# A change to a kernel

A Trainium2 kernel in Tile for eight cores. Each change is traced through the code before it is run; then its result is given, and at the end why.

## The inputs

From the reference program:

~~~python
kernel_name = 'mk_seq_preln_d1_jaxref_r8_7dd5a8'
~~~

The reference program's inputs, by name, type and shape, before any split over the cores:

~~~text
L0_attn_x: bfloat16 [8, 512, 128]
L0_attn_A: bfloat16 [128, 128]
L0_attn_B: bfloat16 [128, 128]
L0_attn_C: bfloat16 [128, 128]
L0_attn_gamma: bfloat16 [128]
L0_attn_beta: bfloat16 [128]
L0_ffn_Wqkv: bfloat16 [6, 128, 3072]
L0_ffn_q_scale: bfloat16 [6, 64]
L0_ffn_k_scale: bfloat16 [6, 64]
L0_ffn_Wo: bfloat16 [6, 1024, 128]
L0_ffn_ln_g: bfloat16 [6, 128]
L0_ffn_ln_b: bfloat16 [6, 128]
L0_ffn_W1: bfloat16 [6, 128, 682]
L0_ffn_b1: bfloat16 [6, 682]
L0_ffn_W2: bfloat16 [6, 341, 128]
L0_ffn_b2: bfloat16 [6, 128]
~~~

## The kernel

This version passes the check below.

~~~python
import ml_dtypes
import numpy as np
from concourse import mybir
from concourse.bass_isa import ReduceOp
F32 = mybir.dt.float32
BF = mybir.dt.bfloat16
I32 = mybir.dt.int32
ALU = mybir.AluOpType
ACT = mybir.ActivationFunctionType
AX = mybir.AxisListType
DEPTH = 6
S = 512
NB = 2
T = S // NB
DI = 341
CH = [(0, 128), (128, 128), (256, 85)]
EPS = 1e-5
W = 16
J = 4
NH = W // J + 1
SCL = 2.0 ** 24
TINY = 2.0 ** -63
RMAX = 1e12 * 2.0 ** -12
OFF = 40.0
DS, VS, RS, YS = 2.0 ** -70, 2.0 ** -80, 2.0 ** 70, 2.0 ** -60
PRI = 600
NLE = "natural_log_exp_and_others"
def input_shard_spec():
    return {"L0_attn_x": (("core_a", "core_b", "hbm"), None, None)}
def _consts():
    p = np.arange(128)
    ident = np.eye(128)
    cen = np.eye(128) - 1.0 / 128
    avg = np.full((128, 128), 1.0 / 128)
    m32 = np.arange(32)
    ssel = (p[:, None] // 32 == m32[None, :] // 8).astype(float)
    rsel = np.concatenate([p[:, None] == 32 * g + 8 * (p[None, :] // 32) for g in range(4)], 1).astype(float)
    ones = np.ones((128, 64))
    k = p[:, None] % 64
    q = np.arange(96)[None, :]
    mask = np.where((q - k >= 0) & (q - k <= 32), OFF, -1e30)
    mask = np.tile(mask[:, None, :], (1, 2, 1)).reshape(128, 192)
    drop = np.eye(128)
    drop[127] = -1
    drop[:, 127] = 0
    id64 = (k == np.arange(64)[None, :]).astype(float)
    parts = [("ident", ident), ("cen", cen), ("avg", avg), ("ssel", ssel), ("rsel", rsel), ("ones", ones), ("dens", ones * DS), ("id64", id64), ("mask", mask), ("drop", drop)]
    off = {}
    n = 0
    for name, v in parts:
        off[name] = (n, v.shape[1])
        n += v.shape[1]
    return np.concatenate([v for _, v in parts], 1).astype(ml_dtypes.bfloat16), off
def _rope():
    half = np.arange(0, 64, 2, dtype=np.float64)
    inv = 1.0 / 10000.0 ** (half / 64)
    t = np.arange(S, dtype=np.float64)
    fr = t[None, :] * inv[:, None]
    base = (half + 0.4 * 64) / (1.4 * 64)
    scale = base[:, None] ** ((t[None, :] - S // 2) / 16.0)
    c, s = np.cos(fr), np.sin(fr)
    nrm = 2.0 ** 12
    tab = np.concatenate([8 * nrm * c * scale, 8 * nrm * s * scale, nrm * c / scale, nrm * s / scale], 0)
    sign = np.where((np.arange(128) // 32) % 2 == 1, -1.0, 1.0)[:, None]
    return np.concatenate([tab, sign], 1).astype(np.float32)
def kernel(tc, ins, outs):
    nc = tc.nc
    PE, DV, AC, PL, SP = nc.tensor, nc.vector, nc.scalar, nc.gpsimd, nc.sync
    cst_np, off = _consts()
    cst_d = nc.inline_tensor(cst_np, name="cstb")
    rope_d = nc.inline_tensor(_rope(), name="ropetab")
    tab_d = nc.dram_tensor("tab_d", [DEPTH, 4, 32, 2, S], BF)
    x_in = ins["L0_attn_x"]
    with tc.sbuf_pool(name="k1", bufs=1) as kp, tc.sbuf_pool(name="w2", bufs=2) as wp:
        def C(n):
            o, w = off[n]
            return cst[:, o:o + w]
        cst = kp.tile([128, cst_np.shape[1]], BF, name="cst")
        xT = kp.tile([128, S], BF, name="xT")
        xnp = kp.tile([128, W + S], BF, name="xnp")
        abcT = kp.tile([128, 3, 128], BF, name="abcT")
        vcol = kp.tile([128, 20], F32, name="vcol")
        lnb_bf = kp.tile([128, 6], BF, name="lnb_bf")
        epst = kp.tile([128, 2], F32, name="epst")
        last = kp.tile([6, DEPTH, 128], BF, name="last")
        b1r = kp.tile([6, 2 * DI], BF, name="b1r")
        H = [kp.tile([128, J, S // J], BF, name=f"h{b}") for b in range(NH)]
        rope = kp.tile([128, S + 1], F32, name="rope")
        qksc = kp.tile([128, DEPTH, 2], F32, name="qksc")
        flag = kp.tile([1, 1], I32, name="flag")
        cnt = kp.tile([128, 1 + NB], F32, name="cnt")
        tot = kp.tile([128, 1], F32, name="tot")
        good = kp.tile([128, 1], BF, name="good")
        idn = C("ident")
        ready = {}
        def tables(l, pool):
            tb = pool.tile([128, 2, S], BF, name=f"tb{l}")
            for t in range(2):
                PL.tensor_scalar(out=tb[:, t, :], in0=rope[:, 0:S], scalar1=qksc[:, l, t:t + 1], scalar2=None, op0=ALU.mult)
            SP.dma_start(tab_d[l].rearrange("a f t s -> (a f) t s"), tb[:])
        def fetch(l):
            wl = wp.tile([128, 3072], BF, name="wqkv")
            SP.dma_start(wl[:], ins["L0_ffn_Wqkv"][l])
            w1l = wp.tile([128, 2 * DI], BF, name="w1")
            SP.dma_start(w1l[:], ins["L0_ffn_W1"][l])
            wol = wp.tile([128, 8, 128], BF, name="wo")
            wov = ins["L0_ffn_Wo"][l].rearrange("(j u p e f) d -> u p e f j d", j=4, u=2, p=2, e=2)
            for u in range(2):
                for p in range(2):
                    m = 32 * (2 * p + u)
                    for e in range(2):
                        SP.dma_start(wol[m:m + 32, e::2, :], wov[u, p, e])
            w2l = wp.tile([128, 3, 128], BF, name="w2")
            PL.memset(w2l[64:128, 2, :], 0.0)
            SP.dma_start(w2l[:, 0:2, :], ins["L0_ffn_W2"][l, 0:256].rearrange("(a p) d -> p a d", p=128))
            SP.dma_start(w2l[0:85, 2, :], ins["L0_ffn_W2"][l, 256:341])
            tabs = wp.tile([128, 4, 2, S], BF, name="tabs")
            for i in range(4):
                SP.dma_start(tabs[32 * i:32 * i + 32], tab_d[l].rearrange("a f t s -> f a t s"))
            return wl, tabs, w1l, wol, w2l
        def prep(l, got, proj):
            wl, tabs, w1l, wol, w2l = got
            wqk = wp.tile([128, 2, 4, 2, 128], BF, name="wqk")
            for qk in (1, 0):
                for t in range(2):
                    PL.tensor_copy(
                        wqk[:, qk, :, t, :].rearrange("p j (i f) -> p j i f", i=4),
                        wl[:, 1024 * qk:1024 * qk + 1024].rearrange("p (j i t f) -> p j i t f", j=4, i=4, t=2)[:, :, :, t, :])
            fold = wp.tile([128, 128], BF, name="fold")
            PL.tensor_scalar(out=fold[:], in0=C("drop"), scalar1=vcol[:, 2 + l:3 + l], scalar2=None, op0=ALU.mult)
            PL.tensor_copy(fold[:, 127:128], lnb_bf[:, l:l + 1])
            w1g = wp.tile([128, 2, 384], BF, name="w1g")
            PL.memset(w1g[:, :, DI:384], 0.0)
            for half in range(2):
                pb1 = proj()
                PE.matmul(pb1[:, 0:DI], lhsT=last[:, l, :], rhs=b1r[:, half * DI:half * DI + DI], start=True, stop=False)
                PE.matmul(pb1[:, 0:DI], lhsT=fold[:], rhs=w1l[:, half * DI:half * DI + DI], start=False, stop=True)
                DV.tensor_copy(w1g[:, half, 0:DI], pb1[:, 0:DI])
            return wl, tabs, wol, w2l, wqk, w1g
        def layers(hsrc, exact, every):
            with (
                tc.sbuf_pool(name="w1p", bufs=1) as w1p,
                tc.sbuf_pool(name="xp", bufs=2) as xp,
                tc.sbuf_pool(name="rp", bufs=1 if exact else 2) as rp,
                tc.psum_pool(name="pb", bufs=1) as pbig,
                tc.psum_pool(name="pp", bufs=2) as pproj,
            ):
                def big(nm):
                    return pbig.tile([128, 2, 512], F32, name=nm)
                def ff():
                    return big("dp")[:, 0]
                def proj():
                    return pproj.tile([128, 512], F32, name="pj")
                def rstd_of(pc, n, pv):
                    sq = rp.tile([128, n], BF, name=f"lnsq{n}")
                    AC.activation(sq[:], pc, ACT.Square)
                    PE.matmul(pv, lhsT=C("avg"), rhs=sq[:], start=True, stop=True)
                    rs = rp.tile([128, n], F32, name=f"lnrs{n}")
                    AC.activation(rs[:], pv, ACT.Ln, bias=epst[:, 0:1])
                    AC.activation(rs[:], rs[:], ACT.Exp, scale=-0.5)
                    return rs
                if exact:
                    every = [w1p.tile([128, 9, T], BF, name=f"again{b}") for b in range(NB)]
                x1 = w1p.tile([128, S], F32, name="x1")
                XN = [w1p.tile([128, T], BF, name=f"xn{b}") for b in range(NB)]
                for b in range(NB):
                    PL.memset(XN[b][96:128, :], 1.0)
                Xv = [xp.tile([128, T], F32, name=f"xnew{b}") for b in range(NB)]
                for b in range(NB):
                    cols = slice(b * T, b * T + T)
                    pc = proj()
                    PE.matmul(pc[:, 0:T].rearrange("p (k j) -> p k j", j=J), lhsT=abcT[:, 2, :], rhs=hsrc[:, b * (T // J):(b + 1) * (T // J), :], start=True, stop=False)
                    PE.matmul(pc[:, 0:T], lhsT=C("cen"), rhs=xnp[:, W + b * T:W + b * T + T], start=False, stop=True)
                    rs = rstd_of(pc[:, 0:T], T, pc[:, T:2 * T])
                    tmp = rp.tile([128, T], F32, name="tmp0")
                    x1b = rp.tile([128, T], BF, name="x1b")
                    DV.tensor_tensor(out=tmp[:], in0=pc[:, 0:T], in1=rs[:], op=ALU.mult)
                    DV.tensor_scalar(out=tmp[:], in0=tmp[:], scalar1=vcol[:, 0:1], scalar2=vcol[:, 1:2], op0=ALU.mult, op1=ALU.add)
                    DV.tensor_tensor(out=x1b[:], in0=tmp[:], in1=xT[:, cols], op=ALU.add)
                    PL.tensor_tensor(out=x1[:, cols], in0=tmp[:], in1=xT[:, cols], op=ALU.add)
                    pc = proj()
                    PE.matmul(pc[:, 0:T], lhsT=C("cen"), rhs=x1b[:], start=True, stop=True)
                    rs = rstd_of(pc[:, 0:T], T, pc[:, T:2 * T])
                    DV.tensor_tensor(out=Xv[b][:], in0=pc[:, 0:T], in1=rs[:], op=ALU.mult)
                def shifted(b, src, before, nm):
                    t = xp.tile([128, T + 1], BF, name=f"{nm}{b}")
                    if b == 0:
                        PL.memset(t[64:128, 0:1], 0.0)
                    else:
                        DV.tensor_copy(t[64:128, 0:1], before[64:128, T - 1:T])
                    DV.tensor_copy(t[64:128, 1:T + 1], src[64:128, :])
                    AC.activation(t[0:64, 0:T], src[0:64, :], ACT.Copy)
                    return t
                def load_w(l):
                    return ready.pop(l, None) or prep(l, fetch(l), proj)
                WLS = {}
                RES = [[None] * NB for _ in range(DEPTH + 1)]
                MID = [[None] * NB for _ in range(DEPTH)]
                RES[0] = Xv
                rots = {}
                vals = {}
                def front(l, b):
                    wl, tabs, wol, w2l, wqk, w1g = WLS[l]
                    t0 = b * T
                    X = RES[l]
                    with tc.high_priority(offset=PRI):
                        xs = shifted(b, X[b], X[b - 1] if b else None, "xsa")
                    rots[l, b, "xs"] = xs
                    parts = {}
                    rs = []
                    for sg in range(2):
                        sqs = {}
                        for qk in (1, 0):
                            sb = rp.tile([128, 2, 2, T], BF, name=f"qsb{qk}{sg}")
                            sq = rp.tile([128, 2, 2, T], BF, name=f"qsq{qk}")
                            for jj in range(2):
                                pj = proj()
                                for t in range(2):
                                    PE.matmul(pj[:, t * T:t * T + T], lhsT=wqk[:, qk, 2 * sg + jj, t, :], rhs=xs[:, 0:T], start=True, stop=True)
                                AC.activation(sb[:, jj].rearrange("p t c -> p (t c)"), pj[:], ACT.Copy)
                                (PL if qk else DV).tensor_tensor(out=sq[:, jj], in0=sb[:, jj], in1=sb[:, jj], op=ALU.mult)
                            parts[sg, qk], sqs[qk] = sb, sq
                        pss = proj()
                        for t in range(2):
                            for qk in (1, 0):
                                for jj in range(2):
                                    m = 32 * (2 * qk + jj)
                                    PE.matmul(pss[m:m + 32, 0:T], lhsT=C("ssel"), rhs=sqs[qk][:, jj, t, :], start=(t == 0), stop=(t == 1),
                                              skip_group_check=True, tile_position=(0, m))
                        lr = rp.tile([128, T], F32, name="lr")
                        AC.activation(lr[:], pss[:, 0:T], ACT.Ln, scale=SCL, bias=epst[:, 1:2])
                        r = rp.tile([128, T], BF, name="r")
                        AC.activation(r[:], lr[:], ACT.Exp, scale=-0.5)
                        DV.tensor_scalar(out=r[:], in0=r[:], scalar1=RMAX, scalar2=None, op0=ALU.min)
                        rs.append(r)
                    values(l, b)
                    for sg in range(2):
                        pr = big("dd").rearrange("p a (j c) -> p (a j) c", j=2)
                        for qk in (1, 0):
                            for jj in range(2):
                                g = 2 * qk + jj
                                PE.matmul(pr[:, g], lhsT=C("rsel")[:, 128 * g:128 * g + 128], rhs=rs[sg][:], start=True, stop=True)
                        for qk in (1, 0):
                            sb = parts[sg, qk]
                            t1 = rp.tile([128, 2, 2, T], BF, name="t1")
                            t2 = rp.tile([128, 2, 2, T], BF, name="t2")
                            o = (rp if qk else w1p).tile([128, 2, 2, T], BF, name=f"rot{qk}{b}{sg}")
                            DV.tensor_tensor(out=t1[:], in0=sb[:], in1=tabs[:, 2 * qk, :, t0:t0 + T][:, None].to_broadcast([128, 2, 2, T]), op=ALU.mult)
                            (PL if sg else DV).tensor_tensor(out=t2[:], in0=sb[:], in1=tabs[:, 2 * qk + 1, :, t0:t0 + T][:, None].to_broadcast([128, 2, 2, T]), op=ALU.mult)
                            DV.tensor_tensor(out=t1[:], in0=t1[:], in1=t2[:, :, ::-1, :], op=ALU.add)
                            DV.tensor_tensor(out=o[:], in0=t1[:], in1=pr[:, 2 * qk:2 * qk + 2][:, :, None].to_broadcast([128, 2, 2, T]), op=ALU.mult)
                            rots[l, b, sg, qk] = o
                def values(l, b):
                    wl, tabs, wol, w2l, wqk, w1g = WLS[l]
                    xs = rots[l, b, "xs"]
                    wv = wl[:, 2048:3072].rearrange("c (j e d) -> c j e d", j=4, e=4)
                    vals[l, b] = []
                    for g in range(T // 64):
                        pv = proj()
                        for h in range(2):
                            PE.matmul(pv[64 * h:64 * h + 64, :].rearrange("k (j u d) -> k j u d", j=4, u=2),
                                      lhsT=xs[:, 64 * g:64 * g + 64],
                                      rhs=wv[:, :, 0::3, :] if h == 0 else wv[:, :, 1:3, :],
                                      start=True, stop=True)
                        v = rp.tile([128, 8, 64], BF, name=f"v{b}{g}")
                        AC.activation(v[:].rearrange("p a d -> p (a d)"), pv[:], ACT.Copy, scale=1.0 if exact else VS)
                        vals[l, b].append(v)
                def scores(l, b, sg):
                    NG = T // 64
                    q, k = rots[l, b, sg, 0], rots[l, b, sg, 1]
                    pieces = [(k, vals[l, b][g], g, 64 * g, 0, min(96, T - 64 * g)) for g in range(NG)]
                    tiles = [pieces[0:2], pieces[2:4]]
                    if b > 0:
                        tiles[0] = [(rots[l, b - 1, sg, 1], vals[l, b - 1][-1], NG - 1, 0, 64, 32)] + tiles[0]
                    pts = []
                    raw = []
                    if exact:
                        mx = w1p.tile([128, 2, 2, T], F32, name="mx")
                        DV.memset(mx[:], -3e38)
                    for ti, tl in enumerate(tiles):
                        sp = big("sp")
                        co = 0
                        places = []
                        for pi, (kt, v, kg, q0, m0, n) in enumerate(tl):
                            for u in range(2):
                                for h in range(2):
                                    PE.matmul(sp[64 * h:64 * h + 64, u, co:co + 2 * n].rearrange("p (j q) -> p j q", j=2),
                                              lhsT=C("id64")[64 * u:64 * u + 64, :],
                                              rhs=C("mask").rearrange("p (j q) -> p j q", j=2)[64 * u:64 * u + 64, :, m0:m0 + n],
                                              start=(pi == 0), stop=False, skip_group_check=True, tile_position=(64 * u, 64 * h))
                            places.append((kt, v, kg, q0, co, n))
                            co += 2 * n
                        for (kt, v, kg, q0, c, n) in places:
                            for j in range(2):
                                for t in range(2):
                                    for i in range(4):
                                        u = i // 2
                                        h = (i % 2) ^ u
                                        PE.matmul(sp[64 * h:64 * h + 64, u, c + j * n:c + j * n + n],
                                                  lhsT=kt[32 * i:32 * i + 32, j, t, 64 * kg:64 * kg + 64],
                                                  rhs=q[32 * i:32 * i + 32, j, t, q0:q0 + n],
                                                  start=False, stop=(t == 1), skip_group_check=True,
                                                  tile_position=(32 * i, 64 * h))
                        pt = rp.tile([128, 2, 448], BF, name=f"pt{ti}{sg}")
                        if exact:
                            sf = w1p.tile([128, 2, 448], F32, name=f"sf{ti}")
                            DV.memset(sf[:], -3e38)
                            DV.tensor_copy(sf[:, :, 0:co], sp[:, :, 0:co])
                            sm = w1p.tile([128, 2, 448], F32, name="sm")
                            sr = w1p.tile([128, 2, 448], F32, name="sr")
                            DV.memset(sm[:], -3e38)
                            DV.tensor_copy(sm[64:128, :, 0:co], sf[64:128, :, 0:co])
                            PL.partition_all_reduce(sr[:].rearrange("p u c -> p (u c)"), sm[:].rearrange("p u c -> p (u c)"), 128, ReduceOp.max)
                            PL.partition_all_reduce(sr[0:64].rearrange("p u c -> p (u c)"), sf[0:64].rearrange("p u c -> p (u c)"), 64, ReduceOp.max)
                            for (kt, v, kg, q0, c, n) in places:
                                DV.tensor_tensor(out=mx[:, :, :, q0:q0 + n], in0=mx[:, :, :, q0:q0 + n],
                                                 in1=sr[:, :, c:c + 2 * n].rearrange("p u (j q) -> p u j q", j=2), op=ALU.max)
                            raw.append((sf, pt, places))
                        else:
                            AC.activation(pt[:, :, 0:co], sp[:, :, 0:co], ACT.Exp)
                        for (kt, v, kg, q0, c, n) in places:
                            pts.append((pt, v, q0, c, n))
                    for sf, pt, places in raw:
                        for (kt, v, kg, q0, c, n) in places:
                            for u in range(2):
                                sv = sf[:, u, c:c + 2 * n].rearrange("p (j q) -> p j q", j=2)
                                DV.tensor_tensor(out=sv, in0=sv, in1=mx[:, u, :, q0:q0 + n], op=ALU.subtract)
                                AC.activation(pt[:, u, c:c + 2 * n], sf[:, u, c:c + 2 * n], ACT.Exp)
                    return pts
                def weighted(sg, pts, ot):
                    order = [(pi, jj, u, p) for pi in range(len(pts)) for jj in range(2) for u in range(2) for p in range(2)]
                    dn = big("dd")[:, 0]
                    po = big("dp")
                    def add(o, lhs, pi, jj, u, p):
                        pt, v, q0, c, n = pts[pi]
                        h, m = p ^ u, 32 * (2 * p + u)
                        PE.matmul(o[m:m + 32, jj * T + q0:jj * T + q0 + n], lhsT=lhs[64 * h:64 * h + 64],
                                  rhs=pt[64 * h:64 * h + 64, u, c + jj * n:c + jj * n + n],
                                  start=(pi == 0 and jj == 0), stop=True, skip_group_check=True, tile_position=(64 * h, m))
                    for pi, jj, u, p in order:
                        add(dn, C("ones" if exact else "dens")[:, 0:32], pi, jj, u, p)
                    AC.activation(dn, dn, ACT.Ln)
                    rc = rp.tile([128, 2 * T], BF, name="rc")
                    AC.activation(rc[:], dn, ACT.Exp, scale=-1.0)
                    for e in range(2):
                        for pi, jj, u, p in order:
                            add(po[:, e], pts[pi][1][:, 2 * (2 * sg + jj) + u, 32 * e:32 * e + 32], pi, jj, u, p)
                    DV.scalar_tensor_tensor(out=ot[:, sg].rearrange("p e j t -> p e (j t)"), in0=rc[:, None, :].to_broadcast([128, 2, 2 * T]),
                                            scalar=1.0 if exact else RS, in1=po[:], op0=ALU.mult, op1=ALU.mult)
                def back(l, b):
                    ot = w1p.tile([128, 2, 2, 2, T], BF, name=f"ot{b}")
                    p0 = scores(l, b, 0)
                    weighted(0, p0, ot)
                    p1 = scores(l, b, 1)
                    weighted(1, p1, ot)
                    with tc.high_priority(offset=PRI):
                        wol = WLS[l][2]
                        py = ff()
                        for a in range(8):
                            j, u = a // 2, a % 2
                            PE.matmul(py[:, 0:T], lhsT=wol[:, a, :], rhs=ot[:, j // 2, u, j % 2, :], start=(a == 0), stop=(a == 7))
                        Xm = xp.tile([128, T], F32, name=f"xm{b}")
                        DV.scalar_tensor_tensor(out=Xm[:], in0=py[:, 0:T], scalar=1.0 if exact else YS, in1=RES[l][b][:], op0=ALU.mult, op1=ALU.add)
                        MID[l][b] = Xm
                def ffn(l, b):
                    wl, tabs, wol, w2l, wqk, w1g = WLS[l]
                    Xm = MID[l]
                    with tc.high_priority(offset=PRI):
                        xs = shifted(b, Xm[b], Xm[b - 1] if b else None, "xsf")
                        pc = ff()
                        PE.matmul(pc[:, 0:T], lhsT=C("cen"), rhs=xs[:, 0:T], start=True, stop=True)
                        rs = rstd_of(pc[:, 0:T], T, pc[:, T:2 * T])
                        xn = XN[b]
                        DV.tensor_tensor(out=xn[0:127], in0=pc[0:127, 0:T], in1=rs[0:127], op=ALU.mult)
                        hh = rp.tile([128, 3 * T], BF, name="hh")
                        ge = rp.tile([128, 3 * T], BF, name="ge")
                        def up(o, half, ci):
                            PE.matmul(o, lhsT=w1g[:, half, 128 * ci:128 * ci + 128], rhs=xn[:], start=True, stop=True)
                        g = big("dp").rearrange("p a c -> p (a c)")
                        for ci in range(3):
                            up(g[:, ci * T:ci * T + T], 1, ci)
                        up(g[:, 3 * T:], 0, 2)
                        AC.activation(ge[:], g[:, 0:3 * T], ACT.Gelu)
                        ld = AC.preload_act_table_set(NLE)
                        tc.keep_in_program_order(ld)
                        for ci in range(2):
                            up(g[:, ci * T:ci * T + T], 0, ci)
                        DV.tensor_tensor(out=hh[:, 0:2 * T], in0=g[:, 0:2 * T], in1=ge[:, 0:2 * T], op=ALU.mult)
                        DV.tensor_tensor(out=hh[:, 2 * T:], in0=g[:, 3 * T:], in1=ge[:, 2 * T:], op=ALU.mult)
                        py = ff()
                        for ci in range(3):
                            PE.matmul(py[:, 0:T], lhsT=w2l[:, ci, :], rhs=hh[:, ci * T:ci * T + T], start=(ci == 0), stop=(ci == 2))
                        Xn = xp.tile([128, T], F32, name=f"xnew{b}")
                        DV.scalar_tensor_tensor(out=Xn[:], in0=py[:, 0:T], scalar=vcol[:, 14 + l:15 + l], in1=Xm[b][:], op0=ALU.add, op1=ALU.add)
                    RES[l + 1][b] = Xn
                def finish(b):
                    xo = rp.tile([128, T], BF, name="xo")
                    DV.tensor_tensor(out=xo[:], in0=RES[DEPTH][b][:], in1=x1[:, b * T:b * T + T], op=ALU.add)
                    ps = proj()
                    for m in range(2):
                        PE.matmul(ps[:, m * 128:m * 128 + 128], lhsT=xo[:, m::2], rhs=idn, start=True, stop=True)
                    mine = every[b][:, 8, :]
                    AC.activation(mine[:, 0:T], ps[:, 0:T], ACT.Copy)
                    if not exact:
                        fin = rp.tile([128, T], BF, name="fin")
                        DV.tensor_scalar(out=fin[:], in0=xo[:], scalar1=0.0, scalar2=0.0, op0=ALU.mult, op1=ALU.is_equal)
                        DV.tensor_reduce(out=cnt[:, 1 + b:2 + b], in_=fin[:], axis=AX.X, op=ALU.add)
                        if b == NB - 1:
                            DV.tensor_copy(mine[:, T:T + 1 + NB], cnt[:])
                    n = every[b].shape[2]
                    with tc.collective(replica_groups=[list(range(8))], shared_outs=[every[b][:, 0:8, :]], sems=1) as cc:
                        (recv,) = cc.sems
                        cc.remote_dma_broadcast_einops(every[b][:, 0:8, :], mine, remote_sem=recv, repeat="R p f -> S p R f")
                        cc.wait_inc(recv, 16, acquire=[every[b][:, 0:8, :]])
                    SP.dma_start(outs[0].rearrange("r (b p m) d -> b p r (m d)", b=NB, m=2)[b], every[b][:, 0:8, 0:T])
                WLS[0] = load_w(0)
                if exact:
                    for l in range(DEPTH):
                        if l:
                            WLS[l] = load_w(l)
                        for b in range(NB):
                            for task in (front, back, ffn):
                                task(l, b)
                    for b in range(NB):
                        finish(b)
                else:
                    for l in range(DEPTH + 1):
                        for task, dl, b in ((front, 0, 0), (ffn, 1, 1), (back, 0, 0), (front, 0, 1), (ffn, 0, 0), (back, 0, 1)):
                            if 0 <= l - dl < DEPTH:
                                task(l - dl, b)
                                if task is ffn and l - dl == DEPTH - 1:
                                    finish(b)
                            if task is front and b == 1 and l + 1 < DEPTH:
                                WLS[l + 1] = load_w(l + 1)
        with (
            tc.sbuf_pool(name="s1", bufs=1) as sp1,
            tc.psum_pool(name="ps0", bufs=4) as pone0,
        ):
            def one():
                return pone0.tile([128, 512], F32, name="one0")
            xt = sp1.tile([128, 4, 128], BF, name="xt")
            AC.preload_act_table_set(NLE)
            SP.dma_start(xt[:], x_in[0].rearrange("(p m) d -> p m d", m=4))
            AC.dma_start(cst[:, 0:384], cst_d[:, 0:384])
            abc = sp1.tile([128, 3, 128], BF, name="abc")
            for i, n in enumerate("BAC"):
                AC.dma_start(abc[:, "ABC".index(n), :], ins["L0_attn_" + n][:, :])
            AC.dma_start(cst[:, 384:], cst_d[:, 384:])
            qk12 = sp1.tile([12, 2, 2, 32], BF, name="qk12")
            for i, n in enumerate("qk"):
                SP.dma_start(qk12[:, i], ins[f"L0_ffn_{n}_scale"].rearrange("l (t f) -> (l t) f", t=2)[:, None, :].to_broadcast([12, 2, 32]))
            SP.dma_start(rope[:], rope_d[:, :])
            vec = sp1.tile([20, 128], BF, name="vec")
            SP.dma_start(vec[0:1, :], ins["L0_attn_gamma"][None, :])
            SP.dma_start(vec[1:2, :], ins["L0_attn_beta"][None, :])
            SP.dma_start(vec[2:8, :], ins["L0_ffn_ln_g"][:, :])
            SP.dma_start(vec[8:14, :], ins["L0_ffn_ln_b"][:, :])
            SP.dma_start(vec[14:20, :], ins["L0_ffn_b2"][:, :])
            SP.dma_start(b1r[:], ins["L0_ffn_b1"][:, :])
            DV.memset(epst[:, 0:1], EPS)
            DV.memset(epst[:, 1:2], TINY)
            DV.memset(xnp[:, 0:W], 0.0)
            DV.memset(last[:], 0.0)
            DV.tensor_copy(last[:, :, 127], idn[0:6, 0:6])
            ps = one()
            for m in range(4):
                PE.matmul(ps[:, m * 128:m * 128 + 128], lhsT=xt[:, m, :], rhs=idn, start=True, stop=True)
            DV.tensor_copy(xT[:].rearrange("f (p m) -> f m p", m=4), ps[:].rearrange("f (m p) -> f m p", m=4))
            pc = one()
            PE.matmul(pc[:], lhsT=C("cen"), rhs=xT[:], start=True, stop=True)
            sq = sp1.tile([128, S], BF, name="sq0")
            AC.activation(sq[:], pc[:], ACT.Square)
            pv = one()
            PE.matmul(pv[:], lhsT=C("avg"), rhs=sq[:], start=True, stop=True)
            rs = sp1.tile([128, S], F32, name="rs0")
            AC.activation(rs[:], pv[:], ACT.Ln, bias=epst[:, 0:1])
            AC.activation(rs[:], rs[:], ACT.Exp, scale=-0.5)
            DV.tensor_tensor(out=xnp[:, W:], in0=pc[:], in1=rs[:], op=ALU.mult)
            ps = one()
            PE.matmul(ps[:, 0:128], lhsT=abc[:, 0, :], rhs=idn, start=True, stop=True)
            PE.matmul(ps[:, 128:256], lhsT=abc[:, 1, :], rhs=idn, start=True, stop=True)
            PE.matmul(ps[:, 256:384], lhsT=abc[:, 2, :], rhs=C("cen"), start=True, stop=True)
            DV.tensor_copy(abcT[:].rearrange("p a b -> p (a b)"), ps[:, 0:384])
            ps = one()
            PE.matmul(ps[:, 0:20], lhsT=vec[0:20, :], rhs=idn[0:20, 0:20], start=True, stop=True)
            DV.tensor_copy(vcol[:], ps[:, 0:20])
            DV.tensor_copy(lnb_bf[:], vcol[:, 8:14])
            ps = one()
            PE.matmul(ps[:, 0:12], lhsT=qk12[:].rearrange("k q d f -> k (q d f)"), rhs=idn[0:12, 0:12], start=True, stop=True)
            DV.tensor_copy(qksc[:].rearrange("p a b -> p (a b)"), ps[:, 0:12])
            DV.tensor_tensor(out=qksc[:, :, 1], in0=qksc[:, :, 1], in1=rope[:, S:S + 1].to_broadcast([128, DEPTH]), op=ALU.mult)
            tables(0, sp1)
            got = fetch(0)
            prev = None
            N = S // J
            for b in range(NH):
                ph = one()
                PE.matmul(ph[:].rearrange("p (j k) -> p j k", j=J), lhsT=abcT[:, 1, :],
                          rhs=xnp[:, J * b:J * b + S].rearrange("p (k j) -> p j k", j=J),
                          start=True, stop=False, skip_group_check=True)
                for j in range(J):
                    sl = ph[:, j * N:j * N + N]
                    if prev is not None:
                        PE.matmul(sl, lhsT=abcT[:, 0, :], rhs=prev, start=False, stop=True, skip_group_check=True)
                    AC.activation(H[b][:, j, :], sl, ACT.Tanh)
                    prev = H[b][:, j, :]
            ld = AC.preload_act_table_set(NLE)
            tc.keep_in_program_order(ld)
            ready[0] = prep(0, got, one)
            for l in range(1, DEPTH):
                tables(l, sp1)
            df = sp1.tile([128, N - 1], F32, name="df")
            DV.tensor_tensor(out=df[:], in0=H[-2][:, J - 1, 1:N], in1=H[-1][:, J - 1, 0:N - 1], op=ALU.subtract)
            DV.tensor_tensor(out=df[:], in0=df[:], in1=df[:], op=ALU.mult)
            DV.tensor_scalar(out=df[:], in0=df[:], scalar1=2.0 ** -14, scalar2=None, op0=ALU.is_le)
            DV.tensor_reduce(out=cnt[:, 0:1], in_=df[:], axis=AX.X, op=ALU.add)
        every = [kp.tile([128, 9, T + 4 * b], BF, name=f"every{b}") for b in range(NB)]
        DV.memset(every[1][:, 8, T + 1 + NB:], 0.0)
        layers(H[-1][:].rearrange("p j k -> p k j"), False, every)
        with tc.psum_pool(name="pf", bufs=1) as pf:
            ps = pf.tile([1, 1], F32, name="pfin")
            DV.tensor_reduce(out=tot[:], in_=every[1][:, 0:8, T:T + 1 + NB], axis=AX.XY, op=ALU.add)
            DV.tensor_scalar(out=good[:], in0=tot[:], scalar1=float(8 * (S // J - 1 + S)), scalar2=None, op0=ALU.is_equal)
            PE.matmul(ps[:], lhsT=C("ones")[:, 0:1], rhs=good[:], start=True, stop=True)
            DV.tensor_scalar(out=flag[:], in0=ps[:], scalar1=128.0, scalar2=None, op0=ALU.not_equal)
        bad = nc.values_load(flag[0:1, 0:1], min_val=0, max_val=1, skip_runtime_bounds_check_because="the flag is a comparison result")
        with tc.If(bad != 0):
            HX = kp.tile([128, S // J, J], BF, name="hx")
            with tc.psum_pool(name="psx", bufs=1) as px:
                ph = px.tile([128, 512], F32, name="phx")
                PE.matmul(ph[:], lhsT=abcT[:, 1, :], rhs=xnp[:, W:], start=True, stop=False, skip_group_check=True)
                hx = HX[:].rearrange("p k j -> p (k j)")
                for i in range(S):
                    if i:
                        PE.matmul(ph[:, i:i + 1], lhsT=abcT[:, 0, :], rhs=hx[:, i - 1:i], start=False, stop=True, skip_group_check=True)
                    AC.activation(hx[:, i:i + 1], ph[:, i:i + 1], ACT.Tanh)
            layers(HX[:], True, None)
~~~

## The check

Each version is built for the chip and then run in the instruction-level simulator with its race detector on. The run must end, and the outputs must be finite and agree with the reference within bounds. A version can fail by a data race, a semaphore race, a deadlock, NaN or inf, wrong values, a read of memory that it has not written, or a refusal by the build. The simulator fills memory that was never written with NaN and refuses most reads of bytes that still belong to an earlier tile. Tile gives a tile its slot at its first write; tiles of one tag take their slots in the order in which the code first writes them, while other ready work may be reordered; a deadlock over slots is found when the kernel is built.

## Change 1, to the kernel above

~~~diff
--- before.py
+++ after.py
@@ -236,10 +236,11 @@
                     values(l, b)
                     for sg in range(2):
                         pr = big("dd").rearrange("p a (j c) -> p (a j) c", j=2)
-                        for qk in (1, 0):
-                            for jj in range(2):
+                        for jj in range(2):
+                            for qk in (1, 0):
                                 g = 2 * qk + jj
-                                PE.matmul(pr[:, g], lhsT=C("rsel")[:, 128 * g:128 * g + 128], rhs=rs[sg][:], start=True, stop=True)
+                                PE.matmul(pr[:, g], lhsT=C("rsel")[32 * g:32 * g + 32, 128 * g:128 * g + 128], rhs=rs[sg][32 * g:32 * g + 32, :], start=True, stop=True,
+                                          skip_group_check=True, tile_position=(32 * g, 0))
                         for qk in (1, 0):
                             sb = parts[sg, qk]
                             t1 = rp.tile([128, 2, 2, T], BF, name="t1")
~~~

### Trace

1. The diff has one hunk, in `front`.
   - The loops swap, so `jj` is outer and `qk` inner. The order of g goes from 2, 3, 0, 1 to 2, 0, 3, 1.
   - The operands shrink to 32 partitions: `C("rsel")[32 * g:32 * g + 32, ...]` and `rs[sg][32 * g:32 * g + 32, :]`.
   - `tile_position=(32 * g, 0)` and `skip_group_check=True` are added.
   - The target is still `pr[:, g]` of tag `dd` in pool `pb`. No tag, shape or semaphore changes.

2. Is the arithmetic kept when only 32 contraction rows are used?
   - `rsel` block g is `p[:, None] == 32 * g + 8 * (p[None, :] // 32)`. Column m is 1 only at row 32g + 8·(m//32), that is 32g, 32g+8, 32g+16 or 32g+24.
   - All of these lie in rows 32g to 32g+31, and the dropped rows multiply by zero.
   - For g=3 the rows are 96, 104, 112 and 120, inside 96:128. The values match, so this closes.

3. Are the bytes read written first, under these names?
   - `r` is a [128, T] tile, written whole by `AC.activation(r[:], lr[:], ACT.Exp, scale=-0.5)` and then clamped by `DV.tensor_scalar(out=r[:], ...)`.
   - Its source `pss[:, 0:T]` is filled for m = 0, 32, 64, 96 by the `ssel` matmuls.
   - `cst` comes from DMA. Every slice of both is covered.

4. Are the operands legal?
   - Both operands start at partition 32g, which is 64, 0, 96, 32 in turn, and the row position is equal to that. The output starts at partition 0, column position 0, with 128 columns.
   - The Trainium skill requires the tile position to agree with the start partitions at 0/32/64/96, and these do.
   - N is T = 256 fp32, 1 KiB, inside one 2 KiB bank.

5. Which banks are written?
   - `big("dd")` is [128, 2, 512] F32, two banks. `pr` views it as four 256-column pieces.
   - g=0 is bank 0 columns 0:256, and g=1 is bank 0 columns 256:512. g=2 and g=3 are the two halves of bank 1.
   - Trips: (jj 0, qk 1) is row tile 64 to bank 1; (0, 0) is row tile 0 to bank 0; (1, 1) is row tile 96 to bank 1; (1, 0) is row tile 32 to bank 0.
   - So row tiles 64 and 96 share bank 1, and row tiles 0 and 32 share bank 0, each over all four quadrants.

6. Does anything order g=2 before g=3 in bank 1?
   - The only matmul of the group between them is g=0, on rows 0–31, which occupies neither row 64–95 nor row 96–127.
   - The TensorE page of the Trainium skill gives four 32-row tiles as running concurrently, with starts about 4 ns apart. N = 256 streams for over 100 ns even at 2.4 GHz, so alternating the banks gives only a few nanoseconds of distance.
   - In-order start and finish on the PE queue does not separate their writes in time.
   - The PSUM page of the Trainium skill states that different row tiles may not access one bank at the same time, that software must synchronise them, and that the pair in one bank × quadrant raises a collision. Disjoint columns do not help, since the unit is the bank.

7. Could Tile insert a wait? Two TensorE instructions on one tensor get queue order only, and two row tiles writing one bank are the stated exception to its bank safety. All four pieces belong to one PSUM tile. No printed line adds a semaphore between them, so the hazard stands.

8. Do the other row-tiled matmuls have the same pattern, which would make the suspicion meaningless?
   - In `scores`, i = 0 goes to bank 0, h 0; i = 1 to bank 0, h 1; i = 2 to bank 1, h 1; i = 3 to bank 1, h 0. Concurrent row tiles land in different bank × quadrants.
   - The mask matmuls pair row half u with bank u.
   - In `weighted`, quadrant m = 32·(2p+u) always takes the row half h = p^u.
   - Within one tiling mode, those placements keep one row strip per bank × quadrant. The changed loop writes all 128 partitions from two strips, so it differs in exactly this respect.

9. Does the start flag damage values? Each matmul has `start=True`, and the second in a bank clears that bank's bits but not its data. Nothing later accumulates into `pr` without `start`, so both halves keep their values. The DVE reads of `pr[:, 2 * qk:2 * qk + 2]` follow tracked writes. No failure comes from here.

10. The first `front(0, 0)` reaches this on its sg=0 trip, before any later use. Operands, sums and initialisation hold up. The finding is g=2 against g=3 in bank 1, then g=0 against g=1 in bank 0: unordered PE writes from different row tiles to one bank and the same quadrants. The remaining doubt is whether the checker treats queue order of row tiles as enough. The forecast is a PSUM bank conflict reported as a data race.

Verdict before the run: it fails with a data race (chance of passing: 18 in 100).

### Result

The version failed with a data race.

~~~text
concourse.bass_interp.WorkerRaceCondition: Worker process crashed during simulation: 1 (exit code 1), 2 (exit code 1), 3 (exit code 1), 4 (exit code 1), 5 (exit code 1), 6 (exit code 1), 7 (exit code 1), 8 (exit code 1)
Worker 1 raised bass_rust.PsumBankConflict: PSUM bank conflict (core 0): PE WRITE(dd_474) and the earlier PE WRITE(dd_474) both use PSUM bank 1, partitions 0-31, and nothing orders them: the earlier instruction is PE instruction #164 and engine PE is only synchronized with PE instructions through #158. PSUM collision: two Tensor Engine matmuls from different row tiles (stationary operands at SBUF partitions 64 and 96, tiling mode 32x128) write the same PSUM bank quadrant (partitions 0-127 and 0-127) without ordering. The PE array runs different row tiles of one tiling mode concurrently; on trn [cut]
Prior Instruction I-475 :  PE Matmult wait:S[DVE_88]>=36 out=[dt.float32@dd_474_set+512:[[1024, 128], [1, 256]]] in=[dt.bfloat16@r_413_set+16384:[[256, 32], [1, 256]], dt.bfloat16@cst_100_set+92832:[[1440, 32], [1, 128]]] start_tensor_calc=True stop_tensor_calc=True tile_size=(32, 128) tile_position=(64, 0) ldweights=False  layer=timed_kernel
Current Instruction I-477 :  PE Matmult out=[dt.float32@dd_474_set+768:[[1024, 128], [1, 256]]] in=[dt.bfloat16@r_413_set+24576:[[256, 32], [1, 256]], dt.bfloat16@cst_100_set+139040:[[1440, 32], [1, 128]]] start_tensor_calc=True stop_tensor_calc=True tile_size=(32, 128) tile_position=(96, 0) ldweights=False  layer=timed_kernel
Prior Instruction Traceback:
File "kernel.py", line 520, in kernel
layers(H[-1][:].rearrange("p j k -> p k j"), False, every)
File "kernel.py", line 431, in layers
task(l - dl, b)
File "kernel.py", line 242, in front
PE.matmul(pr[:, g], lhsT=C("rsel")[32 * g:32 * g + 32, 128 * g:128 * g + 128], 
~~~

## Trying a fix

Step 6 found this: the message's PE instructions I-475 and I-477, row tiles 64 and 96 in mode 32x128, write `dd_474` bank 1 unordered. Bank 0 has the same fault. The repair needs one row tile per bank; bank number is `qk`, so 64-row strips at `64 * qk` supply it.

~~~diff
--- before.py
+++ after.py
@@ -240,6 +240,6 @@
                             for qk in (1, 0):
                                 g = 2 * qk + jj
-                                PE.matmul(pr[:, g], lhsT=C("rsel")[32 * g:32 * g + 32, 128 * g:128 * g + 128], rhs=rs[sg][32 * g:32 * g + 32, :], start=True, stop=True,
-                                          skip_group_check=True, tile_position=(32 * g, 0))
+                                PE.matmul(pr[:, g], lhsT=C("rsel")[64 * qk:64 * qk + 64, 128 * g:128 * g + 128], rhs=rs[sg][64 * qk:64 * qk + 64, :], start=True, stop=True,
+                                          skip_group_check=True, tile_position=(64 * qk, 0))
                         for qk in (1, 0):
                             sb = parts[sg, qk]
~~~

Pieces 0 and 1 use rows 0 to 63 and bank 0; pieces 2 and 3 use rows 64 to 127 and bank 1. Queue order suffices within each bank. The extra 32 rows meet zeros in `rsel`, and `r` is finite there. No space or wait count changes. The remaining risk is an unseen conflict with matmuls of another tiling mode, but reuse of `dd` waits for its readers, so a pass is likely. Chance of passing: 92 in 100.

The patched version passed the check.

The pass confirms that one row tile per bank needs no further ordering in this check; the patched version was not run on a chip. The patch cures the fault. It keeps row tiles and the alternating order, but gives up four 32-row tiles for two 64-row ones, so g = 0 and 1 share a strip, as do g = 2 and 3. Four separate banks are not free: `dp`, `dd`, `sp` and the two `pj` slots fill all eight.

## Why change 1 failed

The deciding rule is on the PSUM page of the Trainium skill: different row tiles of one tiling mode may not write one bank × quadrant unordered, even at disjoint columns. Before the change the same loop used all 128 contraction rows, so it had no row tiles to run concurrently.

A chip would be harmed as well: the skill measures error 1004 for such pairs at four or more fp32 columns, and here there are 256. This kernel on a chip: not run.

The trace in hindsight. The forecast was right. Steps 5 and 6 decided it, and both hold. Step 7's reading that Tile adds no wait, and step 10's doubt about queue order, are both settled by "nothing orders them". The second pair in step 10, g=0 against g=1 in bank 0, is the same fault; the run stopped before reporting it, and the patched version lacks it because both use rows 0 to 63. That the failing trip is sg=0 is likely, since the message does not print sg.

To carry over. When a full-height matmul is cut into row tiles, list for each PSUM bank × quadrant which row tiles write it; two different ones of one tiling mode need real ordering, separate banks or quadrants, or a common row tile, and alternating the issue order or using disjoint columns is not enough.
